# A change to a kernel

A Trainium2 kernel in Tile for eight cores. Each change is traced through the code before it is run; then its result is given, and at the end why.

## The inputs

From the reference program:

~~~python
kernel_name = 'mk_conv_seq_d2_conv_nchw256_17440b'
~~~

The reference program's inputs, by name, type and shape, before any split over the cores:

~~~text
x: bfloat16 [2, 256, 64, 64]
L0_conv_w_qkv: bfloat16 [768, 256]
L0_conv_w_proj: bfloat16 [256, 256]
L1_conv_g_w: bfloat16 [256, 256]
L1_conv_g_b: bfloat16 [256]
L1_conv_theta_w: bfloat16 [64, 64]
L1_conv_theta_b: bfloat16 [64]
L1_conv_phi_w: bfloat16 [64, 192]
L1_conv_phi_b: bfloat16 [64]
L1_conv_W_w: bfloat16 [256, 256]
L1_conv_W_b: bfloat16 [256]
L1_conv_bn_gamma: bfloat16 [256]
L1_conv_bn_beta: bfloat16 [256]
L1_conv_bn_mean: bfloat16 [256]
L1_conv_bn_var: bfloat16 [256]
~~~

## The kernel

This version passes the check below. Lines that stand in the diff are not repeated here, as marked.

~~~python
from concourse import bass, mybir
# ... lines 2 to 14 stand in the diff
    def __init__(self, tc, ins, outs):
        self.tc, self.nc, self.ins, self.out = tc, tc.nc, ins, outs[0]
    def open_pools(self, stack):
        tc = self.tc
        self.cp = stack.enter_context(tc.sbuf_pool(name="const", bufs=1))
        self.wp = stack.enter_context(tc.sbuf_pool(name="work", bufs=2))
        self.pp = stack.enter_context(tc.sbuf_pool(name="pexp", bufs=5))
        self.sp = stack.enter_context(tc.psum_pool(name="spsum", bufs=2))
        self.ap = stack.enter_context(tc.psum_pool(name="acc", bufs=1))
# ... lines 24 to 29 stand in the diff
        pid = nc.sync.partition_id()
        self.xs = [[cp.tile([128, 2, 1024], BF, name=f"x{b}_{j}") for j in range(4)] for b in range(2)]
        xv = [x[b].rearrange("(hf p) h w -> p hf (h w)", hf=2) for b in range(2)]
        def ldx(b, j, lo, hi, eng):
            eng.dma_start(out=self.xs[b][j][:, :, lo:hi], in_=xv[b][:, :, 1024 * j + lo:1024 * j + hi])
        w3 = cp.tile([96, 256], BF, name="w3")
        self.w3 = w3
        wq = ins["L0_conv_w_qkv"].rearrange("(t h r) c -> t h r c", t=3, h=8)
        ldx(0, 0, 0, 512, nc.scalar)
        for t in range(3):
# ... lines 40 to 46 stand in the diff
        nc.sync.dma_start(out=self.vt[12:13, 0:64], in_=ins["L1_conv_phi_b"].rearrange("(a p) -> a p", a=1))
        nc.sync.dma_start(out=self.vt[12:13, 64:128], in_=ins["L1_conv_theta_b"].rearrange("(a p) -> a p", a=1))
        def nat(nm):
            t = cp.tile([128, 2, 256], BF, name="n_" + nm)
            nc.sync.dma_start(out=t[:], in_=ins[nm].rearrange("(a p) c -> p a c", a=2))
            return t
        self.wp_n, self.g_n, self.W_n = nat("L0_conv_w_proj"), nat("L1_conv_g_w"), nat("L1_conv_W_w")
        self.pt_n = cp.tile([128, 256], BF, name="pt_n")
        nc.gpsimd.memset(self.pt_n[:], 0.0)
        nc.sync.dma_start(out=self.pt_n[0:64, 64:256], in_=ins["L1_conv_phi_w"][:, :])
        nc.sync.dma_start(out=self.pt_n[64:128, 0:64], in_=ins["L1_conv_theta_w"][:, :])
        for j in range(4):
            ldx(1, j, 0, 1024, nc.sync)
        self.xo = [cp.tile([128, 2, 4, 128], BF, name=f"xo{b}") for b in range(2)]
        for b in range(2):
            for hf in range(2):
                src = x[b].rearrange("(hf p) h w -> p hf (h w)", hf=2)[:, hf].rearrange("p (e r t) -> p e r t", e=4, r=8)
                nc.sync.dma_start(out=self.xo[b][:, hf, :, :], in_=src[:, :, bass.ds(pid, 1), :].rearrange("p e r t -> p e (r t)"))
    def tiles(self):
        cp, nc = self.cp, self.nc
        self.ident = cp.tile([128, 128], BF, name="ident")
        make_identity(nc, self.ident[:])
# ... lines 69 to 105 stand in the diff
        vT = T([128, 13], "vT", F32)
        self.vT = vT
        ps = self.scr([128, 16], BF)
        nc.tensor.transpose(ps[:, 0:13], self.vt[:, :], self.ident[0:13, 0:13])
        nc.vector.tensor_copy(out=vT[:], in_=ps[:, 0:13])
# ... lines 111 to 139 stand in the diff
                    nc.tensor.transpose(ps[:, ch, 128 * oh:128 * oh + 128], src[:, oh, 128 * ch:128 * ch + 128], self.ident[:])
            nc.vector.tensor_copy(out=dst[:], in_=ps[:])
            yield
        self.ptT = T([128, 2, 128], "ptT")
        ps = self.scr([128, 2, 128], BF)
        for ch in range(2):
            nc.tensor.transpose(ps[:, ch, :], self.pt_n[:, 128 * ch:128 * ch + 128], self.ident[:])
        nc.vector.tensor_copy(out=self.ptT[:], in_=ps[:])
        yield
        ps = self.scr([128, 2])
        for oh in range(2):
            for ch in range(2):
# ... lines 152 to 256 stand in the diff
        nc.vector.tensor_scalar(out=nm[:], in0=m[:], scalar1=-1.0, scalar2=None, op0=ALU.mult)
        ps = self.scr([128, 512])
# ... lines 259 to 375 stand in the diff
        for v in gen:
            yield v
def kernel(tc, ins, outs):
    from contextlib import ExitStack
    k = Kernel(tc, ins, outs)
# ... lines 381 to 392 stand in the diff
~~~

## The check

Each version is built for the chip and then run in the instruction-level simulator with its race detector on. The run must end, and the outputs must be finite and agree with the reference within bounds. A version can fail by a data race, a semaphore race, a deadlock, NaN or inf, wrong values, a read of memory that it has not written, or a refusal by the build. The simulator fills memory that was never written with NaN and refuses most reads of bytes that still belong to an earlier tile. Tile gives a tile its slot at its first write; tiles of one tag take their slots in the order in which the code first writes them, while other ready work may be reordered; a deadlock over slots is found when the kernel is built.

## Change 1, to the kernel above

~~~diff
--- before.py
+++ after.py
@@ -2,13 +2,16 @@
 from concourse.masks import make_identity
 BF = mybir.dt.bfloat16
 F32 = mybir.dt.float32
+I32 = mybir.dt.int32
+U16 = mybir.dt.uint16
 ACTF = mybir.ActivationFunctionType
 ALU = mybir.AluOpType
 AX = mybir.AxisListType
 ENG = mybir.EngineType
 GROUPS = [list(range(8))]
 SCALE = 32.0 ** -0.5
-PAYW = 324
+SAFE = 40.0
+SUPERS = [(0, 1, 2), (3, 4, 5), (6, 7)]
 def input_shard_spec():
     return {}
 class Kernel:
@@ -24,6 +27,10 @@
         self.rp = stack.enter_context(tc.psum_pool(name="scr", bufs=1))
     def scr(self, shape, dt=F32):
         return self.rp.tile(shape, dt, tag="scr", name="scr")
+    def stile(self):
+        return self.sp.tile([128, 3, 512], F32, tag="s", name="s")
+    def ptile(self):
+        return self.pp.tile([128, 3, 512], BF, tag="p", name="p")
     def loads(self):
         nc, cp, ins = self.nc, self.cp, self.ins
         x = ins["x"]
@@ -40,7 +47,7 @@
             nc.sync.dma_start(out=w3[32 * t:32 * t + 32, :], in_=wq[t, bass.ds(pid, 1), :, :].rearrange("h r c -> (h r) c"))
         ldx(0, 0, 512, 1024, nc.scalar)
         for j in range(1, 4):
-            ldx(0, j, 0, 1024, nc.sync if j % 2 else nc.scalar)
+            ldx(0, j, 0, 1024, nc.sync)
         self.vt = cp.tile([13, 128], BF, name="vt")
         for i, nm in enumerate(["g_b", "W_b", "bn_gamma", "bn_beta", "bn_mean", "bn_var"]):
             nc.sync.dma_start(out=self.vt[2 * i:2 * i + 2, :], in_=ins["L1_conv_" + nm].rearrange("(a p) -> a p", a=2))
@@ -69,37 +76,46 @@
         T = lambda shape, name, dt=BF: cp.tile(shape, dt, name=name)
         self.wq4 = T([128, 2, 128], "wq4")
         self.wk4 = T([128, 2, 128], "wk4")
+        self.wqk = T([128, 2, 64], "wqk")
         self.wv = T([128, 2, 32], "wv")
-        self.Q = [[T([128, 512], f"q{b}_{j}") for j in range(8)] for b in range(2)]
-        self.K = [[T([128, 512], f"k{b}_{j}") for j in range(8)] for b in range(2)]
-        self.V = [[T([128, 4, 64], f"v{b}_{j}") for j in range(8)] for b in range(2)]
+        self.Q = [T([128, 4096], f"q{b}") for b in range(2)]
+        self.K = [T([128, 4096], f"k{b}") for b in range(2)]
+        self.V = [T([128, 32, 33], f"v{b}") for b in range(2)]
         for b in range(2):
-            for j in range(8):
-                nc.gpsimd.memset(self.V[b][j][:, :, 32:64], 1.0)
+            nc.gpsimd.memset(self.V[b][:, :, 32:33], 1.0)
         R4 = lambda f: [[f(b, e) for e in range(4)] for b in range(2)]
-        self.att_s = {}
-        self.att_r = R4(lambda b, e: T([32, 8, 128], f"ar{b}{e}"))
-        self.pay = R4(lambda b, e: T([32, PAYW], f"pay{b}{e}"))
-        self.kvk = R4(lambda b, e: [T([128, PAYW], f"kv{b}{e}{k}") for k in range(2)])
+        self.att_s = R4(lambda b, e: T([128, 8, 32], f"as{b}{e}"))
+        self.att_r = R4(lambda b, e: T([128, 8, 32], f"ar{b}{e}"))
+        self.kvr = R4(lambda b, e: T([128, 3, 8, 32], f"kv{b}{e}"))
+        self.kp = [T([128, 3, 32], f"kp{i}") for i in range(2)]
+        self.ones = T([128, 128], "ones")
+        nc.gpsimd.memset(self.ones[:], 1.0)
+        for i in range(2):
+            nc.gpsimd.memset(self.kp[i][64:65, 2, :], 1.0)
+        self.gwa = [[T([128, 2, 257], f"gw{b}{e}") for e in range(4)] for b in range(2)]
         for b in range(2):
             for e in range(4):
-                nc.gpsimd.memset(self.pay[b][e][:], 1.0)
+                nc.gpsimd.memset(self.gwa[b][e][:, :, 256:257], 1.0)
         self.x1 = R4(lambda b, e: T([128, 2, 128], f"x1{b}{e}"))
         self.th = [T([65, 512], f"th{b}") for b in range(2)]
-        self.phiA = [T([65, 1024], f"ph{b}") for b in range(2)]
-        self.osb = [T([128, 4, 2, 128], f"osb{b}") for b in range(2)]
-        self.fin = [T([128, 8, 1024], f"fin{b}") for b in range(2)]
+        self.osb = R4(lambda b, e: T([128, 2, 128], f"osb{b}{e}"))
+        self.fin = R4(lambda b, e: T([128, 8, 256], f"fin{b}{e}"))
         self.mx = [T([128, 4, 4], f"mx{b}", F32) for b in range(2)]
+        self.nrm = T([128, 4, 4], "nrm", F32)
+        self.attx = T([128, 32, 32], "attx")
+        nc.gpsimd.memset(self.attx[:], 0.0)
+        self.mask = T([128, 128], "mask", U16)
     def prep_qkv(self):
         nc = self.nc
+        ps = self.scr([128, 2, 96], BF)
         for hf in range(2):
-            ps = self.scr([128, 96], BF)
-            nc.tensor.transpose(ps[:, :], self.w3[:, 128 * hf:128 * hf + 128], self.ident[0:96, 0:96])
-            for w4, o in ((self.wq4, 0), (self.wk4, 32)):
-                nc.vector.tensor_copy(
-                    out=w4[:, hf, :].rearrange("p (r d) -> p r d", r=4),
-                    in_=ps[:, o:o + 32].unsqueeze(1).to_broadcast([128, 4, 32]))
-            nc.vector.tensor_copy(out=self.wv[:, hf, :], in_=ps[:, 64:96])
+            nc.tensor.transpose(ps[:, hf, :], self.w3[:, 128 * hf:128 * hf + 128], self.ident[0:96, 0:96])
+        for w4, o in ((self.wq4, 0), (self.wk4, 32)):
+            nc.vector.tensor_copy(
+                out=w4[:].rearrange("p c (r d) -> p c r d", r=4),
+                in_=ps[:, :, o:o + 32].unsqueeze(2).to_broadcast([128, 2, 4, 32]))
+        nc.vector.tensor_copy(out=self.wv[:], in_=ps[:, :, 64:96])
+        nc.vector.tensor_copy(out=self.wqk[:], in_=ps[:, :, 0:64])
     def prep_rest(self):
         nc, cp = self.nc, self.cp
         T = lambda shape, name, dt=BF: cp.tile(shape, dt, name=name)
@@ -111,29 +127,21 @@
         gb = T([128, 2], "gb16")
         nc.vector.tensor_copy(out=gb[:], in_=ps[:, 0:2])
         s = T([128, 2], "s_bn", F32)
+        half = T([128, 2], "half", F32)
+        nc.gpsimd.memset(half[:], -0.5)
         nc.vector.tensor_scalar(out=s[:], in0=vT[:, 10:12], scalar1=1e-5, scalar2=None, op0=ALU.add)
-        nc.scalar.activation(out=s[:], in_=s[:], func=ACTF.Sqrt)
-        nc.vector.reciprocal(s[:], s[:])
+        nc.gpsimd.tensor_tensor(out=s[:], in0=s[:], in1=half[:], op=ALU.pow)
+        yield
         nc.vector.tensor_tensor(out=s[:], in0=s[:], in1=vT[:, 4:6], op=ALU.mult)
         tb = T([128, 2], "tb", F32)
         self.tb = tb
         nc.vector.tensor_tensor(out=tb[:], in0=vT[:, 2:4], in1=vT[:, 8:10], op=ALU.subtract)
         nc.vector.tensor_tensor(out=tb[:], in0=tb[:], in1=s[:], op=ALU.mult)
         nc.vector.tensor_tensor(out=tb[:], in0=tb[:], in1=vT[:, 6:8], op=ALU.add)
-        yield
-        self.wpT = T([32, 8, 256], "wpT")
-        for hg in range(2):
-            ps = self.scr([32, 4, 256], BF)
-            for h in range(4):
-                for oh in range(2):
-                    c = (4 * hg + h) * 32
-                    nc.tensor.transpose(ps[:, h, 128 * oh:128 * oh + 128], self.wp_n[:, oh, c:c + 32], self.ident[:])
-            nc.vector.tensor_copy(out=self.wpT[:, 4 * hg:4 * hg + 4, :], in_=ps[:])
-            yield
         for oh in range(2):
             nc.vector.tensor_scalar(out=self.W_n[:, oh, :], in0=self.W_n[:, oh, :], scalar1=s[:, oh:oh + 1], scalar2=None, op0=ALU.mult)
-        self.gT, self.WsT = T([128, 2, 256], "gT"), T([128, 2, 256], "WsT")
-        for dst, src in ((self.gT, self.g_n), (self.WsT, self.W_n)):
+        self.wpT, self.gT, self.WsT = T([128, 2, 256], "wpT"), T([128, 2, 256], "gT"), T([128, 2, 256], "WsT")
+        for dst, src in ((self.wpT, self.wp_n), (self.gT, self.g_n), (self.WsT, self.W_n)):
             ps = self.scr([128, 2, 256], BF)
             for ch in range(2):
                 for oh in range(2):
@@ -152,105 +160,204 @@
                 nc.tensor.matmul(ps[:, oh:oh + 1], self.WsT[:, ch, 128 * oh:128 * oh + 128], gb[:, ch:ch + 1], start=ch == 0, stop=ch == 1)
         nc.vector.tensor_tensor(out=tb[:], in0=tb[:], in1=ps[:, 0:2], op=ALU.add)
         yield
+        self.gwT, self.pwT = T([128, 2, 256], "gwT"), T([128, 2, 128], "pwT")
+        for dst, w, n in ((self.gwT, self.gT, 256), (self.pwT, self.ptT, 128)):
+            ps = self.scr([128, 2, n])
+            for ch in range(2):
+                for kh in range(2):
+                    nc.tensor.matmul(ps[:, ch, :], self.wp_n[:, kh, 128 * ch:128 * ch + 128], w[:, kh, :], start=kh == 0, stop=kh == 1)
+            nc.vector.tensor_copy(out=dst[:], in_=ps[:])
+            yield
     def xslice(self, b, j, ch, lo, n):
         return self.xs[b][j // 2][:, ch, 512 * (j % 2) + lo:512 * (j % 2) + lo + n]
-    def do_q(self, b, j, w=None, dst=None):
-        nc = self.nc
-        w, dst = (w or self.wq4), (dst or self.Q)
+    def proj(self, ps, b, j, w):
+        for ch in range(2):
+            self.nc.tensor.matmul(ps, w[:, ch, :], self.xslice(b, j, ch, 0, 512), start=ch == 0, stop=ch == 1)
+    def do_direct(self, kind, b, j):
+        w, dst = (self.wq4, self.Q) if kind == "q" else (self.wk4, self.K)
         ps = self.scr([128, 512])
-        for ch in range(2):
-            nc.tensor.matmul(ps[:], w[:, ch, :], self.xslice(b, j, ch, 0, 512), start=ch == 0, stop=ch == 1)
-        nc.vector.tensor_copy(out=dst[b][j][:], in_=ps[:])
-    def do_k(self, b, j):
-        self.do_q(b, j, self.wk4, self.K)
+        self.proj(ps[:], b, j, w)
+        self.nc.vector.tensor_copy(out=dst[b][:, 512 * j:512 * j + 512], in_=ps[:])
+    def do_qk(self, b, j):
+        nc = self.nc
+        ps = self.scr([64, 512])
+        self.proj(ps[:], b, j, self.wqk)
+        st = self.wp.tile([64, 512], BF, name="stage")
+        nc.vector.tensor_copy(out=st[:], in_=ps[:])
+        for r in range(4):
+            for i, dst in enumerate((self.Q, self.K)):
+                nc.sync.dma_start(out=dst[b][32 * r:32 * r + 32, 512 * j:512 * j + 512], in_=st[32 * i:32 * i + 32, :])
     def do_v(self, b, j):
         nc = self.nc
         ps = self.scr([128, 4, 32])
         for kt in range(4):
             for ch in range(2):
                 nc.tensor.matmul(ps[:, kt, :], self.xslice(b, j, ch, 128 * kt, 128), self.wv[:, ch, :], start=ch == 0, stop=ch == 1)
-        nc.vector.tensor_copy(out=self.V[b][j][:, :, 0:32], in_=ps[:])
-    def evac(self, b, c, acc):
+        nc.vector.tensor_copy(out=self.V[b][:, 4 * j:4 * j + 4, 0:32], in_=ps[:])
+    def norms(self, b):
         nc, wp = self.nc, self.wp
-        t1 = wp.tile([64, 512], F32, name="ev1", bufs=1)
-        nc.vector.tensor_copy(out=t1[:], in_=acc[64:128, :])
-        t2 = wp.tile([64, 512], F32, name="ev2", bufs=1)
-        nc.vector.tensor_tensor(out=t2[:], in0=acc[0:64, :], in1=t1[:], op=ALU.add)
-        tr = wp.tile([32, 16, 32], F32, name="ev3", bufs=1)
-        nc.vector.transpose(tr[:].rearrange("p a b -> p (a b)"), t2[32:64, :])
-        rc = wp.tile([32, 16], F32, name="ev4")
-        nc.vector.reciprocal(rc[:], tr[:, :, 0])
-        bc = wp.tile([32, 16, 32], F32, name="ev5", bufs=1)
-        nc.vector.tensor_copy(out=bc[:], in_=rc[:].unsqueeze(2).to_broadcast([32, 16, 32]))
-        rb = wp.tile([32, 512], F32, name="ev6", bufs=1)
-        nc.vector.transpose(rb[:], bc[:].rearrange("p a b -> p (a b)"))
-        if c % 2 == 0:
-            self.att_s[b, c // 2] = wp.tile([32, 8, 128], BF, name="att_s")
-        dst = self.att_s[b, c // 2][:].rearrange("p s f -> p (s f)")[:, 512 * (c % 2):512 * (c % 2) + 512]
-        nc.vector.tensor_tensor(out=dst, in0=t2[0:32, :], in1=rb[:], op=ALU.mult)
+        for i, t in enumerate((self.Q, self.K)):
+            for q in range(4):
+                sq = wp.tile([32, 1024], BF, name="sq")
+                nc.gpsimd.tensor_tensor(out=sq[:], in0=t[b][0:32, 1024 * q:1024 * q + 1024], in1=t[b][0:32, 1024 * q:1024 * q + 1024], op=ALU.mult)
+                yield
+                ps = self.scr([128, 8])
+                for k in range(8):
+                    nc.tensor.matmul(ps[:, k:k + 1], sq[:, 128 * k:128 * k + 128], self.ones[0:32, 0:1], start=True, stop=True)
+                nc.vector.tensor_reduce(out=self.nrm[:, 2 * b + i, q:q + 1], in_=ps[:], axis=AX.X, op=ALU.max)
+                yield
+    def flag(self):
+        nc, wp = self.nc, self.wp
+        n16 = wp.tile([128, 4], F32, name="n16", bufs=1)
+        nc.vector.tensor_reduce(out=n16[:], in_=self.nrm[:], axis=AX.X, op=ALU.max)
+        nb = wp.tile([128, 4], BF, name="nb", bufs=1)
+        nc.vector.tensor_scalar(out=nb[:], in0=n16[:], scalar1=1.01, scalar2=None, op0=ALU.mult)
+        ps = self.scr([1, 4, 128], BF)
+        for i in range(4):
+            nc.tensor.transpose(ps[:, i, :], nb[:, i:i + 1], self.ident[:])
+        m = wp.tile([1, 4], F32, name="fm", bufs=1)
+        nc.vector.tensor_reduce(out=m[:], in_=ps[:], axis=AX.X, op=ALU.max)
+        yield
+        pr = wp.tile([1, 2], F32, name="fp", bufs=1)
+        mv = m[:].rearrange("p (b i) -> p b i", b=2)
+        nc.vector.tensor_tensor(out=pr[:], in0=mv[:, :, 0], in1=mv[:, :, 1], op=ALU.mult)
+        ok = wp.tile([1, 2], F32, name="fo", bufs=1)
+        nc.vector.tensor_scalar(out=ok[:], in0=pr[:], scalar1=(SAFE / SCALE) ** 2, scalar2=None, op0=ALU.is_le)
+        bad = wp.tile([1, 1], F32, name="fb", bufs=1)
+        nc.vector.tensor_tensor(out=bad[:], in0=ok[:, 0:1], in1=ok[:, 1:2], op=ALU.mult)
+        nc.vector.tensor_scalar(out=bad[:], in0=bad[:], scalar1=-1.0, scalar2=1.0, op0=ALU.mult, op1=ALU.add)
+        fi = wp.tile([1, 1], I32, name="fi", bufs=1)
+        nc.vector.tensor_copy(out=fi[:], in_=bad[:])
+        b16 = wp.tile([1, 1], BF, name="fb16", bufs=1)
+        nc.vector.tensor_copy(out=b16[:], in_=bad[:])
+        ps = self.scr([128, 1])
+        nc.tensor.matmul(ps[:], self.ones[0:1, :], b16[:], start=True, stop=True)
+        nc.vector.tensor_copy(out=self.mask[:], in_=ps[:].to_broadcast([128, 128]))
+        self.fi = fi
+        yield
+    def fallback(self):
+        nc, tc, wp = self.nc, self.tc, self.wp
+        fv = nc.values_load(self.fi[0:1, 0:1], engines=mybir.ALL_ENGINES, min_val=0, max_val=1)
+        with tc.If(fv > 0):
+            for b in range(2):
+                with tc.For_i(0, 32) as i:
+                    s, p = self.stile(), self.ptile()
+                    q = self.Q[b][0:32, bass.ds(i * 128, 128)]
+                    mx = wp.tile([128, 8], F32, name="fmx", bufs=1)
+                    for k in range(8):
+                        nc.tensor.matmul(s[:, 0, :], q, self.K[b][0:32, 512 * k:512 * k + 512], start=True, stop=True)
+                        nc.vector.tensor_reduce(out=mx[:, k:k + 1], in_=s[:, 0, :], axis=AX.X, op=ALU.max)
+                    nm = wp.tile([128, 1], F32, name="fnm", bufs=1)
+                    nc.vector.tensor_reduce(out=nm[:], in_=mx[:], axis=AX.X, op=ALU.max)
+                    nc.vector.tensor_scalar(out=nm[:], in0=nm[:], scalar1=-SCALE, scalar2=None, op0=ALU.mult)
+                    for k in range(8):
+                        nc.tensor.matmul(s[:, 0, :], q, self.K[b][0:32, 512 * k:512 * k + 512], start=True, stop=True)
+                        nc.scalar.activation(out=p[:, 0, :], in_=s[:, 0, :], func=ACTF.Exp, scale=SCALE, bias=nm[:])
+                        tp = self.scr([128, 4, 128], BF)
+                        for a in range(4):
+                            nc.tensor.transpose(tp[:, a, :], p[:, 0, 128 * a:128 * a + 128], self.ident[:])
+                        pt = p[:, 1, :].rearrange("p (a q) -> p a q", a=4)
+                        nc.vector.tensor_copy(out=pt, in_=tp[:])
+                        for a in range(4):
+                            nc.tensor.matmul(s[:, 1, 0:33], pt[:, a, :], self.V[b][:, 4 * k + a, :], start=k + a == 0, stop=k == 7 and a == 3)
+                    r = wp.tile([128, 1], F32, name="fr", bufs=1)
+                    nc.vector.reciprocal(r[:], s[:, 1, 32:33])
+                    nc.vector.tensor_scalar(out=self.attx[:, bass.ds(i, 1), :].rearrange("p a d -> p (a d)"), in0=s[:, 1, 0:32], scalar1=r[:], scalar2=None, op0=ALU.mult)
+                if b == 0:
+                    for e in range(4):
+                        nc.vector.tensor_copy(out=self.att_s[0][e][:], in_=self.attx[:, 8 * e:8 * e + 8, :])
+    def evac(self, b, cs, acc):
+        nc, wp = self.nc, self.wp
+        n = len(cs)
+        rc = wp.tile([128, 3, 4], F32, name="rc")
+        nc.vector.reciprocal(rc[:, 0:n, :], acc[:, 0:n, :, 32])
+        for i, c in enumerate(cs):
+            dst = self.att_s[b][c // 2][:, 4 * (c % 2):4 * (c % 2) + 4, :]
+            nc.vector.tensor_tensor(out=dst, in0=acc[:, i, :, 0:32], in1=rc[:, i, :].unsqueeze(2).to_broadcast([128, 4, 32]), op=ALU.mult)
+        if b == 1:
+            for i, c in enumerate(cs):
+                dst = self.att_s[b][c // 2][:, 4 * (c % 2):4 * (c % 2) + 4, :]
+                nc.vector.copy_predicated(dst, self.mask[:].rearrange("p (a d) -> p a d", a=4), self.attx[:, 4 * c:4 * c + 4, :])
+            for c in cs:
+                if c % 2:
+                    self.a2a(b, c // 2)
     def a2a(self, b, e):
         cc = self.cc
         sem = self.sem_a[b][e]
-        inc = cc.remote_dma_broadcast_einops(self.att_r[b][e][:], self.att_s[b, e][:], remote_sem=sem, rearrange="R p S f -> S p R f")
+        inc = cc.remote_dma_broadcast_einops(self.att_r[b][e][:], self.att_s[b][e][:], remote_sem=sem, rearrange="R p S f -> S p R f")
         cc.wait_inc(sem, inc, acquire=[self.att_r[b][e][:]])
     def post(self, b, e):
         nc, wp = self.nc, self.wp
-        ps = self.scr([128, 2, 128])
+        fast = b == 1 and e == 3
+        ps = self.scr([128, 2, 128], BF)
+        av = self.att_r[b][e][:].rearrange("p h d -> p (h d)")
+        for ch in range(2):
+            nc.tensor.transpose(ps[:, ch, :], av[:, 128 * ch:128 * ch + 128], self.ident[:])
+        aT = wp.tile([128, 2, 128], BF, name="aT")
+        nc.vector.tensor_copy(out=aT[:], in_=ps[:])
+        if not fast:
+            yield
+        x1 = self.x1[b][e]
+        xo = self.xo[b][:, :, e, :]
+        def residual():
+            ps = self.scr([128, 2, 128])
+            for oh in range(2):
+                for ch in range(2):
+                    nc.tensor.matmul(ps[:, oh, :], self.wpT[:, ch, 128 * oh:128 * oh + 128], aT[:, ch, :], start=ch == 0, stop=ch == 1)
+            nc.vector.tensor_tensor(out=x1[:], in0=ps[:], in1=xo, op=ALU.add)
+        if fast:
+            ps = self.ap.tile([128, 3, 128], F32, tag="acc", name="cv")
+            ops = [(self.gT, self.ptT, xo), (self.gwT, self.pwT, aT[:])]
+        else:
+            residual()
+            yield
+            ps = self.scr([128, 3, 128])
+            ops = [(self.gT, self.ptT, x1[:])]
+        n = len(ops)
+        for oh in range(3):
+            for k, (g, pt, src) in enumerate(ops):
+                for ch in range(2):
+                    w = g[:, ch, 128 * oh:128 * oh + 128] if oh < 2 else pt[:, ch, :]
+                    nc.tensor.matmul(ps[:, oh, :], w, src[:, ch, :], start=k + ch == 0, stop=k == n - 1 and ch == 1)
+        kp = self.kp[e % 2]
         for oh in range(2):
-            for h in range(8):
-                nc.tensor.matmul(ps[:, oh, :], self.wpT[:, h, 128 * oh:128 * oh + 128], self.att_r[b][e][:, h, :], start=h == 0, stop=h == 7)
-        x1 = self.x1[b][e]
-        nc.vector.tensor_tensor(out=x1[:], in0=ps[:], in1=self.xo[b][:, :, e, :], op=ALU.add)
-        yield
-        ps = self.scr([128, 3, 128])
-        for oh in range(2):
-            for ch in range(2):
-                nc.tensor.matmul(ps[:, oh, :], self.gT[:, ch, 128 * oh:128 * oh + 128], x1[:, ch, :], start=ch == 0, stop=ch == 1)
-        for ch in range(2):
-            nc.tensor.matmul(ps[:, 2, :], self.ptT[:, ch, :], x1[:, ch, :], start=ch == 0, stop=ch == 1)
-        gp = wp.tile([128, 2, 32], BF, name="gp")
-        for oh in range(2):
-            nc.vector.tensor_reduce(out=gp[:, oh, :], in_=ps[:, oh, :].rearrange("p (r w t) -> p w r t", r=2, t=2), axis=AX.XY, op=ALU.max)
+            nc.vector.tensor_reduce(out=kp[:, oh, :], in_=ps[:, oh, :].rearrange("p (r w t) -> p w r t", r=2, t=2), axis=AX.XY, op=ALU.max)
         phf = wp.tile([64, 32], F32, name="phf")
         nc.vector.tensor_reduce(out=phf[:], in_=ps[0:64, 2, :].rearrange("p (r w t) -> p w r t", r=2, t=2), axis=AX.XY, op=ALU.max)
-        ph = wp.tile([64, 32], BF, name="phb")
-        nc.vector.tensor_scalar(out=ph[:], in0=phf[:], scalar1=self.vT[0:64, 12:13], scalar2=None, op0=ALU.add)
+        nc.vector.tensor_scalar(out=kp[0:64, 2, :], in0=phf[:], scalar1=self.vT[0:64, 12:13], scalar2=None, op0=ALU.add)
+        cc, sem = self.cc, self.sem_k[b][e]
+        inc = cc.remote_dma_broadcast_einops(self.kvr[b][e][:], kp[:], remote_sem=sem, repeat="R p a f -> S p a R f")
+        cc.wait_inc(sem, inc, acquire=[self.kvr[b][e][:]])
         nc.vector.tensor_scalar(out=self.th[b][0:64, 128 * e:128 * e + 128], in0=ps[64:128, 2, :], scalar1=self.vT[64:128, 12:13], scalar2=None, op0=ALU.add)
-        yield
-        ps = self.scr([32, 256])
-        for ch in range(2):
-            nc.tensor.matmul(ps[:], gp[:, ch, :], self.WsT[:, ch, :], start=ch == 0, stop=ch == 1)
-        pay = self.pay[b][e]
-        nc.vector.tensor_copy(out=pay[:, 0:256], in_=ps[:])
-        pst = self.scr([32, 64], BF)
-        nc.tensor.transpose(pst[:], ph[:], self.ident[0:64, 0:64])
-        nc.vector.tensor_copy(out=pay[:, 258:322], in_=pst[:])
-        cc, sem = self.cc, self.sem_k[b][e]
-        inc = 0
+        if fast:
+            residual()
+        yield
+    def phi(self, b, kt, rows):
+        return self.kvr[b][kt // 2][0:rows, 2].rearrange("p r k -> p (r k)")[:, 128 * (kt % 2):128 * (kt % 2) + 128]
+    def gw(self, b, e, tail=False):
+        nc = self.nc
+        ps = self.scr([128, 2, 256])
         for k in range(2):
-            inc += cc.remote_dma_broadcast_einops(self.kvk[b][e][k][:], pay[16 * k:16 * k + 16, :], remote_sem=sem, repeat="R p f -> S (R p) f")
-        cc.wait_inc(sem, inc, acquire=[t[:] for t in self.kvk[b][e]])
-        yield
-    def keys(self, b, e):
-        nc = self.nc
-        ps = self.scr([65, 2, 128], BF)
-        for k in range(2):
-            nc.tensor.transpose(ps[:, k, :], self.kvk[b][e][k][:, 258:323], self.ident[:])
-        nc.vector.tensor_copy(out=self.phiA[b][:, 256 * e:256 * e + 256], in_=ps[:].rearrange("p a b -> p (a b)"))
-        yield
-    def l1max(self, b, e, qp):
-        nc = self.nc
-        ps = self.scr([128, 2, 256])
-        for i in range(2):
-            q = 2 * qp + i
-            nc.tensor.matmul(ps[:, i, :], self.th[b][0:64, 128 * q:128 * q + 128], self.phiA[b][0:64, 256 * e:256 * e + 256], start=True, stop=True)
-        nc.vector.tensor_reduce(out=self.mx[b][:, 2 * qp:2 * qp + 2, e], in_=ps[:], axis=AX.X, op=ALU.max)
-    def l1(self, b):
+            for ch in range(2):
+                nc.tensor.matmul(ps[:, k, :], self.kvr[b][e][:, ch].rearrange("p r k -> p (r k)")[:, 128 * k:128 * k + 128], self.WsT[:, ch, :], start=ch == 0, stop=ch == 1)
+        cp = nc.scalar.copy if tail else nc.vector.tensor_copy
+        cp(out=self.gwa[b][e][:, :, 0:256], in_=ps[:])
+    def l1max(self, b, e, qs, ps):
+        nc = self.nc
+        for i, q in enumerate(qs):
+            nc.tensor.matmul(ps[:, i, :], self.th[b][0:64, 128 * q:128 * q + 128], self.kvr[b][e][0:64, 2].rearrange("p r k -> p (r k)"), start=True, stop=True)
+        nc.vector.tensor_reduce(out=self.mx[b][:, qs[0]:qs[0] + len(qs), e], in_=ps[:, 0:len(qs), :], axis=AX.X, op=ALU.max)
+    def maxes(self, b, e):
+        self.gw(b, e)
+        yield
+        todo = [(k, (e,)) for k in range(e)] + [(e, (0, 1)), (e, (2, 3))]
+        todo = [(k, tuple(q for q in qs if q <= e)) for k, qs in todo]
+        for k, qs in todo:
+            if qs:
+                self.l1max(b, k, qs, self.scr([128, 2, 256]))
+                yield
+    def negmax(self, b):
         nc, wp = self.nc, self.wp
-        for e in range(4):
-            for qp in range(2):
-                self.l1max(b, e, qp)
-                yield
         m = wp.tile([128, 4], F32, name="m1")
         nc.vector.tensor_reduce(out=m[:], in_=self.mx[b][:], axis=AX.X, op=ALU.max)
         nm = wp.tile([128, 4], BF, name="nm1")
@@ -259,117 +366,234 @@
         for q in range(4):
             nc.tensor.matmul(ps[64:65, 128 * q:128 * q + 128], nm[:, q:q + 1], self.ident[:], start=True, stop=True)
         nc.vector.tensor_copy(out=self.th[b][64:65, :], in_=ps[64:65, :])
+    def send_out(self, b, q):
+        cc, sem, nc = self.cc, self.sem_o[b][q], self.nc
+        fin = self.fin[b][q]
+        inc = cc.remote_dma_broadcast_einops(fin[:], self.osb[b][q][:].rearrange("p h t -> p (h t)"), remote_sem=sem, repeat="R p f -> S p R f")
+        cc.wait_inc(sem, inc, acquire=[fin[:]])
+    def store(self, b, q):
+        nc = self.nc
+        o = self.xs[b][q]
+        fv = self.fin[b][q][:].rearrange("p r (h t) -> p r h t", h=2)
+        ov = self.out[b].rearrange("(oh p) h w -> p oh (h w)", oh=2)
+        for oh in range(2):
+            nc.vector.tensor_copy(out=o[:, oh, :].rearrange("p (r t) -> p r t", r=8), in_=fv[:, :, oh, :])
+            nc.sync.dma_start(out=ov[:, oh, 1024 * q:1024 * q + 1024], in_=o[:, oh, :])
+    def l1_s(self, b, s, kts):
+        for i, kt in enumerate(kts):
+            self.nc.tensor.matmul(s[:, i, :], self.phi(b, kt, 65), self.th[b][:, :], start=True, stop=True)
+    def yav(self, b, y, pt, q, kts):
+        for kt in kts:
+            self.nc.tensor.matmul(y, pt[kt][:, 128 * q:128 * q + 128], self.gwa[b][kt // 2][:, kt % 2, :], start=kt == 0, stop=kt == 7)
+    def ynorm(self, y, act):
+        nc, wp = self.nc, self.wp
+        r = wp.tile([128, 1], F32, name="r1")
+        nc.vector.reciprocal(r[:], y[:, 256:257])
+        yn = wp.tile([128, 256], BF, name="yn")
+        if act:
+            nc.scalar.activation(out=yn[:], in_=y[:, 0:256], func=ACTF.Copy, scale=r[:])
+        else:
+            nc.vector.tensor_scalar(out=yn[:], in0=y[:, 0:256], scalar1=r[:], scalar2=None, op0=ALU.mult)
+        return yn
+    def yout(self, b, q, yn, yt):
+        nc = self.nc
+        for oh in range(2):
+            nc.tensor.transpose(yt[:, oh, :], yn[:, 128 * oh:128 * oh + 128], self.ident[:])
+        for oh in range(2):
+            nc.vector.scalar_tensor_tensor(out=self.osb[b][q][:, oh, :], in0=yt[:, oh, :], scalar=self.tb[:, oh:oh + 1], in1=self.x1[b][q][:, oh, :], op0=ALU.add, op1=ALU.add)
+        self.send_out(b, q)
+    def l1(self, b):
+        nc = self.nc
+        self.negmax(b)
         yield
         pt = []
         for lo, n in ((0, 3), (3, 3), (6, 2)):
-            s = self.sp.tile([128, 3, 512], F32, tag="s", name="s")
-            p = self.pp.tile([128, 3, 512], BF, tag="p", name="p")
-            for i in range(n):
-                nc.tensor.matmul(s[:, i, :], self.phiA[b][:, 128 * (lo + i):128 * (lo + i) + 128], self.th[b][:, :], start=True, stop=True)
+            s, p = self.stile(), self.ptile()
+            self.l1_s(b, s, range(lo, lo + n))
             nc.scalar.activation(out=p[:, 0:n, :], in_=s[:, 0:n, :], func=ACTF.Exp)
             pt += [p[:, i, :] for i in range(n)]
             yield
         for q in range(4):
             y = self.scr([128, 257])
-            for kt in range(8):
-                nc.tensor.matmul(y[:], pt[kt][:, 128 * q:128 * q + 128], self.kvk[b][kt // 2][kt % 2][:, 0:257], start=kt == 0, stop=kt == 7)
-            r = wp.tile([128, 1], F32, name="r1")
-            nc.vector.reciprocal(r[:], y[:, 256:257])
-            yn = wp.tile([128, 256], BF, name="yn")
-            nc.vector.tensor_scalar(out=yn[:], in0=y[:, 0:256], scalar1=r[:], scalar2=None, op0=ALU.mult)
-            yield
-            yt = self.scr([128, 2, 128], BF)
-            for oh in range(2):
-                nc.tensor.transpose(yt[:, oh, :], yn[:, 128 * oh:128 * oh + 128], self.ident[:])
-            for oh in range(2):
-                nc.vector.scalar_tensor_tensor(out=self.osb[b][:, q, oh, :], in0=yt[:, oh, :], scalar=self.tb[:, oh:oh + 1], in1=self.x1[b][q][:, oh, :], op0=ALU.add, op1=ALU.add)
-            yield
-        cc, sem = self.cc, self.sem_o[b]
-        src = self.osb[b][:].rearrange("p e h t -> p (e h t)")
-        inc = cc.remote_dma_broadcast_einops(self.fin[b][:], src, remote_sem=sem, repeat="R p f -> S p R f")
-        cc.wait_inc(sem, inc, acquire=[self.fin[b][:]])
-        yield
-        fv = self.fin[b][:].rearrange("p r (e h t) -> p r e h t", e=4, h=2)
-        ov = self.out[b].rearrange("(oh p) h w -> p oh (h w)", oh=2)
-        for oh in range(2):
-            for e in range(4):
-                nc.sync.dma_start(out=ov[:, oh, 1024 * e:1024 * e + 1024].rearrange("p (r t) -> p r t", r=8), in_=fv[:, :, e, oh, :])
-        yield
+            self.yav(b, y[:], pt, q, range(4))
+            yield
+            self.yav(b, y[:], pt, q, range(4, 8))
+            yn = self.ynorm(y, False)
+            yield
+            self.yout(b, q, yn, self.scr([128, 2, 128], BF))
+            yield
+        for q in range(4):
+            self.store(b, q)
+            yield
+    def l1_tail(self, b):
+        nc = self.nc
+        self.negmax(b)
+        sa, sb = self.stile(), self.stile()
+        pa, pb, pc = self.ptile(), self.ptile(), self.ptile()
+        self.l1_s(b, sa, range(0, 3))
+        nc.scalar.activation(out=pa[:], in_=sa[:], func=ACTF.Exp)
+        self.l1_s(b, sb, range(3, 6))
+        nc.scalar.activation(out=pb[:], in_=sb[:], func=ACTF.Exp)
+        sc = [self.ap.tile([128, 1, 512], F32, tag="acc", name="sc"), self.scr([128, 1, 512])]
+        for i in range(2):
+            self.l1_s(b, sc[i], [6 + i])
+            nc.scalar.activation(out=pc[:, i, :], in_=sc[i][:, 0, :], func=ACTF.Exp)
+        pt = [pa[:, i, :] for i in range(3)] + [pb[:, i, :] for i in range(3)] + [pc[:, i, :] for i in range(2)]
+        ya, yb = self.stile(), self.stile()
+        y = [ya[:, i, 0:257] for i in range(3)] + [yb[:, 0, 0:257]]
+        for q in range(3):
+            self.yav(b, y[q], pt, q, range(0, 3))
+        for q in range(3):
+            self.yav(b, y[q], pt, q, range(3, 6))
+        self.yav(b, y[3], pt, 3, range(0, 6))
+        for q in range(4):
+            self.yav(b, y[q], pt, q, range(6, 8))
+            yn = self.ynorm(y[q], True)
+            yt = self.scr([128, 2, 128], BF) if q % 2 else self.ap.tile([128, 2, 128], BF, tag="acc", name="yt")
+            self.yout(b, q, yn, yt)
+        for q in range(4):
+            self.store(b, q)
+    def order(self):
+        items = []
+        for b in range(2):
+            for cs in SUPERS:
+                for j in range(8):
+                    if b == 0 and cs[0] == 0 and j == 0:
+                        items += [(b, cs, c, kt) for c in cs for kt in range(4)]
+                    else:
+                        items += [(b, cs, c, 4 * j + kt) for kt in range(4) for c in cs]
+        return items
     def run(self):
         nc, tc = self.nc, self.tc
         self.prep_qkv()
-        items = [(b, c, t) for b in range(2) for c in range(8) for t in range(32)]
+        items = self.order()
         groups = [items[i:i + 3] for i in range(0, len(items), 3)]
         done = set()
         def need(kind, b, j):
-            if (kind, b, j) not in done:
+            if (kind, b, j) in done:
+                return False
+            if kind == "v":
+                self.do_v(b, j)
                 done.add((kind, b, j))
-                {"q": self.do_q, "k": self.do_k, "v": self.do_v}[kind](b, j)
-        def bg_qkv(b, q0):
+            elif b == 0 and j < 3:
+                self.do_direct(kind, b, j)
+                done.add((kind, b, j))
+            else:
+                self.do_qk(b, j)
+                done.update({("q", b, j), ("k", b, j)})
+            return True
+        s = self.stile()
+        for i, w in enumerate((self.wq4, self.wk4)):
+            self.proj(s[:, i, :], 0, 0, w)
+        nc.vector.tensor_copy(out=self.Q[0][:, 0:512], in_=s[:, 0, :])
+        nc.scalar.copy(out=self.K[0][:, 0:512], in_=s[:, 1, :])
+        done.update({("q", 0, 0), ("k", 0, 0)})
+        def first():
+            for kind, j in [("q", 1), ("q", 2), ("v", 0), ("k", 1), ("v", 1), ("k", 2), ("v", 2)]:
+                if need(kind, 0, j):
+                    yield
+            for j in range(3, 8):
+                for kind in "kv":
+                    if need(kind, 0, j):
+                        yield
+        def second():
+            yield from self.prep_rest()
             for j in range(8):
                 for kind in "kv":
-                    if (kind, b, j) not in done:
-                        need(kind, b, j)
+                    if need(kind, 1, j):
                         yield
-            for j in range(q0, 8):
-                if ("q", b, j) not in done:
-                    need("q", b, j)
-                    yield
-        def chain():
-            yield from self.at(0, bg_qkv(0, 1))
-            yield from self.at(6, self.prep_rest())
-            yield from self.at(30, bg_qkv(1, 0))
+            yield from self.norms(0)
+            yield from self.norms(1)
+            yield from self.flag()
+        def third():
+            yield from self.at(90, iter(()))
             for e in range(4):
-                yield from self.at(96 + 4 * e, self.post(0, e))
+                yield from self.post(0, e)
+                yield
             for e in range(4):
-                yield from self.at(122 + e, self.keys(0, e))
-            yield from self.at(128, self.l1(0))
-        def chain1():
-            for e in range(4):
-                yield from self.at((8 + 2 * e + 2) * 32 // 3 + 8, self.post(1, e))
-            for e in range(4):
-                yield from self.at(0, self.keys(1, e))
-            yield from self.at(0, self.l1(1))
+                yield from self.maxes(0, e)
+            yield from self.l1(0)
+        def fourth(e):
+            yield from self.post(1, e)
+            yield
+            yield from self.maxes(1, e)
         self.g = 0
-        bg, bg1 = chain(), chain1()
+        A, B = first(), second()
+        C = third()
+        D = [fourth(e) for e in range(3)]
+        ready = {}
         pq = []
         accs = {}
         def av(p, its):
-            for i, (b, c, t) in enumerate(its):
+            for i, (b, cs, c, t) in enumerate(its):
                 need("v", b, t // 4)
-                if t == 0:
-                    accs[b, c] = self.ap.tile([128, 512], F32, tag="acc", name="acc")
-                h = 64 * (t % 2)
-                acc = accs[b, c]
-                nc.tensor.matmul(acc[h:h + 64, :], self.V[b][t // 4][:, t % 4, :], p[:, i, :], start=t < 2, stop=t >= 30, tile_position=(0, h))
-                if t == 31:
-                    self.evac(b, c, acc)
-                    if c % 2:
-                        self.a2a(b, c // 2)
+                new = (b, cs) not in accs
+                if new:
+                    accs[b, cs] = [self.ap.tile([128, 3, 4, 33], F32, tag="acc", name="acc"), 0]
+                acc, cnt = accs[b, cs]
+                accs[b, cs][1] = cnt + 1
+                last = cnt + 1 == 32 * len(cs)
+                for k in range(4):
+                    nc.tensor.matmul(
+                        acc[:, cs.index(c), k, :], p[:, i, 128 * k:128 * k + 128], self.V[b][:, t, :],
+                        start=new and k == 0, stop=last and k == 3, skip_group_check=True)
+                if last:
+                    self.evac(b, cs, acc)
+                    for c2 in cs:
+                        if c2 % 2:
+                            ready[b, c2 // 2] = self.g
+                    if b == 0 and cs == SUPERS[-1]:
+                        for _ in B:
+                            pass
+                        self.fallback()
+                        for e in range(4):
+                            self.a2a(0, e)
         for g, its in enumerate(groups):
             self.g = g
-            s = self.sp.tile([128, 3, 512], F32, tag="s", name="s")
-            for i, (b, c, t) in enumerate(its):
+            for (b, cs, c, t) in its:
                 need("q", b, c)
                 need("k", b, t // 4)
+            s = self.stile()
+            for i, (b, cs, c, t) in enumerate(its):
                 r = 32 * ((3 * g + i) % 4)
-                nc.tensor.matmul(s[:, i, :], self.K[b][t // 4][r:r + 32, 128 * (t % 4):128 * (t % 4) + 128], self.Q[b][c][r:r + 32, :], start=True, stop=True, tile_position=(r, 0))
-            p = self.pp.tile([128, 3, 512], BF, tag="p", name="p")
+                nc.tensor.matmul(s[:, i, :], self.K[b][r:r + 32, 128 * t:128 * t + 128], self.Q[b][r:r + 32, 512 * c:512 * c + 512], start=True, stop=True, tile_position=(r, 0))
+            p = self.ptile()
             n = len(its)
             nc.scalar.activation(out=p[:, 0:n, :], in_=s[:, 0:n, :], func=ACTF.Exp, scale=SCALE)
             pq.append((p, its))
             if len(pq) > 2:
                 av(*pq.pop(0))
-            if g > 4 or g % 2:
-                if next(bg, "end") == "end":
-                    next(bg1, None)
+            if g < 6 or g % 2 == 0:
+                order = (A, B)
+            else:
+                order = (B, A)
+            for gen in order:
+                if next(gen, "end") != "end":
+                    break
+            else:
+                if next(C, "end") == "end":
+                    for e in range(3):
+                        if (1, e) in ready and g >= ready[1, e] + 3 and next(D[e], "end") != "end":
+                            break
         while pq:
             av(*pq.pop(0))
         self.g = 10 ** 6
-        for _ in bg:
+        for gen in [C] + D:
+            for _ in gen:
+                pass
+        for _ in self.post(1, 3):
             pass
-        for _ in bg1:
-            pass
+        b, e = 1, 3
+        t = self.stile()
+        tv = t[:].rearrange("p a (h k) -> p a h k", h=2)
+        for k in range(3):
+            self.l1max(b, k, (3,), tv[:, k])
+        t = self.stile()
+        tv = t[:].rearrange("p a (h k) -> p a h k", h=2)
+        self.l1max(b, e, (0, 1), tv[:, 0])
+        self.l1max(b, e, (2, 3), tv[:, 1])
+        self.gw(b, e, True)
+        self.l1_tail(b)
     def at(self, g0, gen):
         while self.g < g0:
             yield "wait"
@@ -381,12 +605,12 @@
     with ExitStack() as stack:
         k.open_pools(stack)
         k.tiles()
-        recv = [t[:] for bt in k.att_r for t in bt] + [t[:] for bt in k.kvk for et in bt for t in et] + [t[:] for t in k.fin]
-        with tc.collective(replica_groups=GROUPS, shared_outs=recv, sems=18) as cc:
+        recv = [t[:] for bt in k.att_r for t in bt] + [t[:] for bt in k.kvr for t in bt] + [t[:] for bt in k.fin for t in bt]
+        with tc.collective(replica_groups=GROUPS, shared_outs=recv, sems=24) as cc:
             k.cc = cc
             k.sem_a = [[cc.sems[4 * b + e] for e in range(4)] for b in range(2)]
             k.sem_k = [[cc.sems[8 + 4 * b + e] for e in range(4)] for b in range(2)]
-            k.sem_o = [cc.sems[16 + b] for b in range(2)]
+            k.sem_o = [[cc.sems[16 + 4 * b + e] for e in range(4)] for b in range(2)]
             k.loads()
             with tc.manual_schedule(engines={ENG.PE, ENG.Activation, ENG.DVE}):
                 k.run()
~~~

### Trace

1. The diff in order.
 - Constants: `PAYW` goes; `SAFE`, `SUPERS`, I32 and U16 arrive.
 - Helpers: `stile`/`ptile` wrap tags "s" and "p".
 - Loads: `ldx(0, 1..3)` all go on sync.
 - Tiles: Q, K and V are merged per batch; `att_s`/`att_r` become [128,8,32]. `kvr` [128,3,8,32] and two `kp` [128,3,32] replace `pay`/`kvk`. `gwa`, `ones`, `attx`, `mask` and `nrm` are new; `osb` and `fin` are split per e.
 - Prep: pow on gpsimd replaces Sqrt; `wpT` is relaid; `gwT` and `pwT` are new.
 - Projection: `do_qk` replicates by DMA.
 - New `norms`, `flag`, `fallback`.
 - `evac` uses an accumulator [128,3,4,33].
 - `post`, `gw`, `maxes`, `l1`, `l1_tail`, `store` and `run` are rewritten. Semaphores go from 18 to 24.

2. PSUM space. "s" is 3 banks times 2 bufs = 6, "acc" 1, "scr" 1: eight in all. The new acc is 3·4·33·4 = 1584 bytes, `y` is 1028 bytes, `ps` [128,2,256] F32 is 2048. Each fits one bank.

3. Do the twelve regions of one acc bank clear one another? `start=new and k == 0` is true only for the first matmul of a super. The Trainium skill's PSUM page says a first_mm clears the bits of the whole bank, and a later write overwrites where the bit is clear and adds where it is set. First trip: c=0, k=0 clears; k=1..3 overwrite their own columns. Later c=1 overwrites on its first touch; t=31 adds. `last` is cnt+1 == 96 for three chunks and 64 for (6,7). All accumulate correctly.

4. Row tiles. `r = 32 * ((3 * g + i) % 4)` with output `s[:, i, :]`: i picks a 2 KiB bank, so neighbouring matmuls from different row tiles write different banks. Within one group this is closed by the i index.

5. Can `y = self.scr(...)` held over a yield meet another scr tile, bufs=1? `l1(0)` runs inside C, which is reached only when A and B are exhausted. `second()` has by then done every k, v and (through `do_qk`, which marks both) q for b=1. D runs only after C ends. The main loop otherwise takes "s", "p" and "acc". No scr tile comes between the two halves of y.

6. Slots of "p", 5. `l1(0)` holds three; the main loop has p(g-2) and p(g-1) pending when p(g) asks. That makes six. The release needs `av(g-2)`, which depends on p(g-2) and sits on TensorE after s(g), not after p(g). It can run, so no cycle forms. In the tail pa, pb, pc are three, and ya, yb follow the exponentials that release sa, sb.

7. Fallback position. 256 items of b=0 end at group 85, item 0; av lags two groups, so the call falls near g=87, before `at(90)` lets C begin. B is drained first, so `self.fi` and `mask` exist. `attx` is memset to 0 before any predicated copy. Three main p tiles are live, two more are taken, one in each `For_i`: at most five of five.

8. Max coverage. e=0 gives (k0,q0); e=1 gives (0,q1),(1,q0..1); e=2 gives (0,q2),(1,q2),(2,q0..1),(2,q2); e=3 gives seven more. 1+3+5+7 = 16 entries of `mx`. For b=1 the tail supplies the seven of e=3. Complete.

9. Fast post. g·x1 = g·xo + (g·Wp)·aT; `gwT` is wp_n against gT summed over kh, in layout [c, o]. `cv` holds three groups, each finished before the next start. `residual()` writes x1 before `yout`. Values agree.

10. Exchange. `att_s` slot 4·(c%2)+k is the token block sent to rank S, the same 128 tokens as `xo` under pid. Sends: c=1→e0, 3→e1, 5→e2, 7→e3. For b=0 they come after the fallback. Semaphores: 0..7, 8..15, 16..23, distinct.

11. `kp` is shared by e and e+2. Is a source overwritten under a send? The passing code rotated `att_s` from a bufs=2 pool as a remote source, so the source is a tracked access; the same tracking orders the rewrite of `kp`.

12. Who writes all of `kp` before it is sent? Send: `remote_dma_broadcast_einops(self.kvr[b][e][:], kp[:], ...)`, 128 partitions × 3 × 32. Slots 0 and 1: `out=kp[:, oh, :]`, all 128 partitions. Slot 2: `kp[0:64, 2, :]` from phi, and `memset(self.kp[i][64:65, 2, :], 1.0)`, one partition. Partitions 65..127 of slot 2, 63 × 64 bytes, have no writer under this name, in either buffer, on any trip. The removed block had `memset(self.pay[b][e][:], 1.0)`, which covered every byte it sent.

13. Are those bytes consumed? `phi(b, kt, 65)` takes rows 0..64, `l1max` rows 0..63, `gw` only slots 0 and 1. So the garbage lands in `kvr` rows 65..127 of slot 2 and no arithmetic touches it; outputs would stay finite. Yet the send itself reads never-written memory on the first `post(0, 0)`, on every schedule. The listed check counts a read of unwritten memory as a failure.

14. Remaining places. `store` reuses `xs[b][q]` after its projections, a tracked tile. `copy_predicated` takes a U16 mask of the same shape. `pow` on gpsimd has SBUF operands only. SBUF does not grow: `phiA`, `pay` and the `ev` tiles go, and `att_r` shrinks.

15. Weighing: arithmetic, slots and semaphores close. The one standing fault is the full-tile send of `kp` with 63 unwritten partitions in slot 2, certain on every schedule; it is harmless to the outputs if a DMA may carry the NaN fill along. The forecast is that the unwritten read is met first, with real doubt whether a copy alone is refused.

Verdict before the run: it reads memory that it has not written, or goes out of bounds (chance of passing: 42 in 100).

### Result

The version read memory that it had not written, or went out of bounds.

~~~text
concourse.bass_interp.WorkerFailure: Worker process crashed during simulation: 1 (exit code 1), 2 (exit code 1), 3 (exit code 1), 4 (exit code 1), 5 (exit code 1), 6 (exit code 1), 7 (exit code 1), 8 (exit code 1)
Worker 1 raised RuntimeError: Attempt to read data for sbuf tensor kp0_153 (id: 41) accessed memory that's partially uninitialized
(The other workers' errors are in this exception's `raised`, and on stderr.)
~~~

## Trying a fix

Step 12 already found this fault. The message's `kp0_153` is `self.kp[0]`, whose first send is in `post(0, 0)`, and "partially uninitialized" fits partitions 65 to 127 of slot 2. `kp1` has the same hole. A repair can write slot 2 in full before the phi rows are laid over it.

~~~diff
--- before.py
+++ after.py
@@ -92,5 +92,5 @@
         nc.gpsimd.memset(self.ones[:], 1.0)
         for i in range(2):
-            nc.gpsimd.memset(self.kp[i][64:65, 2, :], 1.0)
+            nc.gpsimd.memset(self.kp[i][:, 2, :], 1.0)
         self.gwa = [[T([128, 2, 257], f"gw{b}{e}") for e in range(4)] for b in range(2)]
         for b in range(2):
~~~

The memset now covers all 128 partitions of slot 2 in both buffers, and `post` later rewrites only rows 0 to 63, so row 64 stays 1.0 and the send reads written bytes. No space or count changes. The risk is a second fault hidden by the first: the fallback loop, the predicated copy, or the reuse of `kp` under remote traffic in the later, so far unexecuted part. Chance of passing: 72 in 100.

The patched version passed the check.

The pass confirms the cause and, for the simulator, the slots and semaphores. The patch cures the fault for the check and gives up no part of the change. Rows 64 to 127 would do: the wider memset also puts the first phi write of each buffer behind it. The forecast calls the fallback loop "later, so far unexecuted"; `self.fallback()` stands before `post(0, 0)` in program order. The pass does not show whether its arm ran. The patched version was not run on a chip.

## Why change 1 failed

The deciding rule comes from the message: the simulator refuses a read of never-written bytes of an SBUF tile by a send that only copies them on. The old kernel sent slices of `pay`, covered whole by `nc.gpsimd.memset(self.pay[b][e][:], 1.0)`. On a chip the stray bytes would be carried but never used, as the row ranges in step 13 show.

On a chip. Only the checker objects to this; by the code and the pages no harm to the result on a chip follows (not run).

The trace in hindsight. Step 12 decided it, by counting the partitions of slot 2 that have no writer and noting the full memset that was removed. Step 13 traced the consumers correctly. The doubt that step 15 left open, whether a copy alone is refused, is settled: the simulator refuses the read itself. Step 11 rested partly on an inference about tracking of `kp` as a remote source; the patched version keeps the two rotating buffers and passes the check, which supports it for the simulator only. The slot count of step 6 likewise agrees with that pass.

To carry over. When a change packs several fields into one tile and sends the whole tile, list the writers of every partition of every field, including padding that no receiver uses, and compare with the full memset that the old payload had.
